# A change to a kernel

A Trainium2 kernel in raw Bass for eight cores. Each change is traced through the code before it is run; then its result is given, and at the end why.

## The inputs

From the reference program:

~~~python
kernel_name = 'mk_adaln_d2_jaxref_r8_2eeb36'
~~~

The reference program's inputs, by name, type and shape, before any split over the cores:

~~~text
L0_attn_x: float32 [16, 512, 128]
L0_attn_Wq: float32 [128, 512]
L0_attn_Wk: float32 [128, 512]
L0_attn_Wv: float32 [128, 512]
L0_attn_Wout: float32 [512, 128]
L0_attn_bout: float32 [128]
L0_ffn_w_gate: float32 [128, 8]
L0_ffn_w_expert: float32 [128, 128]
L0_ffn_b_expert: float32 [128]
L0_c: float32 [16, 128]
L0_wmod: float32 [128, 768]
L1_attn_Wq: float32 [128, 128]
L1_attn_Wk: float32 [128, 128]
L1_attn_Wv: float32 [128, 128]
L1_attn_bias_table: float32 [255, 16]
L1_attn_ln_gamma: float32 [128]
L1_attn_ln_beta: float32 [128]
L1_ffn_w_router: float32 [128, 8]
L1_ffn_w_gating: float32 [128, 8]
L1_ffn_w_gate: float32 [8, 128, 512]
L1_ffn_w_up: float32 [8, 128, 512]
L1_ffn_w_down: float32 [8, 512, 128]
L1_c: float32 [16, 128]
L1_wmod: float32 [128, 768]
~~~

## The kernel

This version passes the check below. Parts that the changes do not touch are left out, as marked.

~~~python
import numpy as np
import concourse.bass as bass
from concourse import mybir
from concourse.alu_op_type import AluOpType as ALU
from contextlib import ExitStack
F32 = mybir.dt.float32
F32R = mybir.dt.float32r
I32 = mybir.dt.int32
ACT = mybir.ActivationFunctionType
X = mybir.AxisListType.X
CORES = 8
BATCHES, S, D = 16, 512, 128
# ... lines 13 to 16 left out
P = 128
NC = S // P
EPS = 1e-5
H0, DH0 = 8, 64
PAIRS = H0 // 2
# ... lines 22 to 25 left out
G, HG = 4, 4
# ... lines 27 to 36 left out
def path_steps(total):
# ... lines 38 to 69 left out
    for s in (("load",), ("init", 0), ("ln", 0), ("lnb", 0), ("init", 1), ("ht", 0), ("scb",),
              ("proj0", 0), ("v0", 0), ("v0", 1), ("gates",), ("xp",)):
        add(0, *s)
    for i in range(4):
        add(0, "max0", 0, i)
    add(0, "proj0", 1)
    add(0, "init", 2)
    add(0, "mt0", 0)
    for k in range(total):
        for p in range(PAIRS):
            maxima, turned = ahead(k, p)
            prev = (k, p - 1) if p else (k - 1, PAIRS - 1)
            for jc in range(NC):
# ... lines 83 to 92 left out
                if k == 0 and (p, jc) in ((1, 0), (2, 0)):
                    add(0, "init", 2 + p)
                if jc == 1 and prev[0] >= 0:
                    add(prev[0], "z0", prev[1])
                if jc == 1 and 0 < PAIRS * k + p <= E1:
                    add(k, "expert", PAIRS * k + p - 1)
# ... lines 99 to 117 left out
        for jc in range(NC):
# ... lines 119 to 166 left out
def mixture_steps(k):
    steps = []
    for n in range(NF + 2):
        if n < NF:
            steps.append((k, ("gu", n)))
        if n >= 2:
            steps.append((k, ("down", n - 2)))
    return steps
UNITS = {"gates", "ht", "v0", "proj0", "max0", "mt0", "sc0", "z0", "out0", "gate0", "pos", "v1", "tv",
         "proj1", "max1", "mt1", "sc1", "d1", "nat", "route", "gu", "count", "full"}
SIDE = {"gates", "mt0", "z0", "out0", "count", "full", "pos"}
# ... lines 178 to 181 left out
        self.path, self.k, self.col = path, k, path.cols[k]
# ... lines 183 to 189 left out
        self.slot, self.before, last, n = {}, {}, [None] * (NU + 1), 0
# ... lines 191 to 203 left out
    def __init__(self, sem, per, early, base=0):
        self.sem, self.per, self.early, self.base = sem, per, early, base
    def at(self, path, batch, n=0):
        assert -self.per <= n < self.per
        if n < 0:
            batch, n = batch - 1, n + self.per
        if batch < 0:
            return self.base
        has = self.early if path.prefix(batch) else self.per
        before = sum(self.early if path.prefix(k) else self.per for k in range(batch))
        return self.base + before + min(n + 1, has)
class Chain:
    def __init__(self, sem):
        self.sem, self.n = sem, 0
# ... lines 218 to 220 left out
def build_program(nc, x, cT, wmod, wqkv0, wout0, bout0, wg0, we0, be0, wqk1, wv1T, table, t_last,
                  gamma, beta, wr1, wgu1, wd1, counted, out):
    ctx = ExitStack()
    with ctx:
        def sb(name, shape, dt=F32):
            return ctx.enter_context(nc.sbuf_tensor(name, shape, dt))
        def sem(name):
            return ctx.enter_context(nc.semaphore(name))
        def signal(name, per, early, base=0):
            return Signal(sem(name), per, early, base)
# ... lines 231 to 243 left out
        wgate = sb("wgate", [P, 2, 2, D])
        ident = sb("ident", [P, P])
# ... lines 246 to 252 stand in the diff
        gam = sb("gam", [P, D])
        bet = sb("bet", [P, D])
# ... lines 255 to 263 left out
        shift = sb("shift", [P, NC])
        nrm = sb("nrm", [P, NC, D])
# ... lines 266 to 279 stand in the diff
        sm3 = sb("sm3", [P, NC, E1])
# ... lines 281 to 287 stand in the diff
        hs = sb("hs", [P, NH, S])
        th = sb("th", [P, 2, S])
# ... lines 290 to 297 stand in the diff
        rz0 = th[:, 0, :]
        rzb = th[:, 1, :]
# ... lines 300 to 316 left out
        ring = [ctx.enter_context(nc.psum_tensor(f"ring{u}", [P, 2, S], F32)) for u in range(NU)]
        O = ctx.enter_context(nc.psum_tensor("O", [P, S], F32))
        side = ctx.enter_context(nc.psum_tensor("Y", [P, 1, S], F32))
# ... lines 320 to 329 left out
        s_rows = sem("selector_rows_written")
        s_ffn = sem("loaded_ffn")
# ... lines 332 to 339 stand in the diff
        s_modc = sem("mod_columns")
# ... lines 341 to 366 left out
        down_ps = signal("down_ps", NF, 0)
# ... lines 368 to 374 stand in the diff
        oc0_up = signal("oc0_up", PAIRS, PAIRS)
# ... lines 376 to 378 left out
        hi1_up = signal("hi1_up", 2 * G, 0)
# ... lines 380 to 385 left out
        gates_up = signal("gates_up", 1, 1)
# ... lines 387 to 393 stand in the diff
        o0_up = signal("o0_up", PAIRS, PAIRS)
# ... lines 395 to 420 left out
        km_up = signal("km_up", HG * G, 0)
        g1_up = signal("g1_up", 1, 0)
        xb_up = signal("xb_up", 1, 0)
# ... lines 424 to 430 stand in the diff
            if k == "gates":
                return gates_up, 0
            if k == "ht":
                return (h32_up[s[1]]), 0
# ... lines 435 to 441 stand in the diff
                return m0_up, s[1]
# ... lines 443 to 475 left out
        def run(eng, parts, chains=()):
            def walk(path, steps):
                for k, step in steps:
                    if step[0] in parts:
                        parts[step[0]](path.batches[k], *step[1:])
            walk(SHORT, SHORT.steps[:JOINED])
            counts = [c.n for c in chains]
            eng.wait_ge(flag_up.sem, flag_up.at(SHORT, EARLY - 1))
            with eng.If(eng.value_load(flag[0:1, 0:1], min_val=0, max_val=1) > 0):
                walk(LONG, LONG.steps[JOINED:])
            with eng.Else():
                for c, n in zip(chains, counts):
                    c.n = n
                walk(SHORT, SHORT.steps[JOINED:])
        def unit(ph, *s):
            return ring[ph.path.slot[ph.k, s]]
# ... lines 492 to 499 left out
        w0_parts = [slice(H0 * DH0 * q, H0 * DH0 * (q + 1)) for q in range(3)]
        def as32(ap):
            return ap.bitcast(F32)
# ... lines 503 to 506 left out
        def _(sp):
            xv = x.rearrange("b (c p) d -> b p c d", p=P)
            ov = out.rearrange("b (c p) d -> b p c d", p=P)
            sp.dma_start(craw, cT).then_inc(s_c, 16)
            sp.dma_start(xin[:, :, :], xv[0]).then_inc(x_in.sem, 16)
            for l in range(2):
                sp.dma_start(rawm.rearrange("p (l k) d -> p l k d", l=2)[:, :, 2 * l:2 * l + 2, :],
                             wmod[:, :, 3 * l:3 * l + 2, :]).then_inc(s_mod, 16)
            sp.dma_start(raw0, wqkv0).then_inc(s_wq, 16)
            for k in range(2):
                sp.dma_start(wgate[:, :, k, :], wmod[:, :, 2 + 3 * k, :]).then_inc(s_wgate, 16)
            sp.dma_start(bo[:, :], bout0.partition_broadcast(P)).then_inc(s_bo, 16)
            def init(ph, n):
                if n == 2:
                    sp.dma_start(raw1, wqk1).then_inc(s_w1, 16)
                    sp.wait_ge(s_tab, 1)
                    sp.dma_start(rawt[:, P:P + TAB], table).then_inc(s_tabx, 16)
                    for dst, src in ((wo[:, :, :], wout0.rearrange("(a p) d -> p a d", p=P)),
# ... lines 525 to 529 left out
                        sp.dma_start(dst, src).then_inc(s_small, 16)
                if n == 4:
                    sp.wait_ge(s_tab, 2)
                    sp.dma_start(tabx, rawt).then_inc(stored.sem, 16)
                    sp.wait_ge(stored.sem, 16)
                    sp.dma_start(biasd[:, :, :], bass.AP(tensor=tabx.tensor, offset=0,
                                                         ap=[[1, P], [384, H1], [1, 2 * P]])).then_inc(s_tabx, 16)
            def expert(ph, e):
                sp.dma_start(wgu[:, e, :, :], wgu1[:, e, :, :]).then_inc(s_ffn, 16)
                sp.dma_start(wd[:, e, :, :], wd1[:, e, :, :]).then_inc(s_ffn, 16)
            def load(ph):
                if ph.k == 0:
                    return
# ... lines 543 to 558 stand in the diff
                        rows = slice(2 * i, 2 * i + 2)
                        sp.wait_ge(fout_up.sem, fout_up.at(ph.path, ph.k, i))
# ... lines 561 to 567 stand in the diff
            pool.memset(upper[:, :], 1.0).then_inc(s_gconst, 1)
            pool.memset(mask[:, :], 1.0).then_inc(s_gconst, 1)
            pool.wait_ge(s_gconst, 3)
            pool.affine_select(out=ident[:, :], in_=ident[:, :], compare_op=ALU.not_equal, fill=1.0,
                               base=0, pattern=[[-1, P]], channel_multiplier=1).then_inc(s_gconst, 1)
            pool.affine_select(out=upper[:, :], in_=upper[:, :], compare_op=ALU.is_ge, fill=0.0,
                               base=0, pattern=[[1, P]], channel_multiplier=-1).then_inc(s_gconst, 1)
            for qd in range(3):
                for lo in (True, False):
                    mk = mask[QR * qd:QR * qd + QR, :]
                    pool.affine_select(out=mk, in_=mk, compare_op=ALU.is_ge, fill=0.0,
                                       base=0 if lo else DH1 - 1, pattern=[[-DH1 if lo else DH1, HG]],
                                       channel_multiplier=1 if lo else -1).then_inc(s_gconst, 1)
                    pool.wait_ge(s_gconst, 6 + 2 * qd + (not lo))
            pool.memset(neghalf[:, :], -0.5).then_inc(s_gconst, 1)
# ... lines 583 to 588 stand in the diff
                if ph.k == 0:
                    pool.wait_ge(s_silu, 2)
                pool.tensor_copy(scb, sT[:, :, ph.col:ph.col + 1].broadcast_to([P, 2, P])).then_inc(scb_up.sem, 1)
            def xp(ph):
# ... lines 593 to 599 left out
                pool.tensor_tensor(xres[:, ph.par, :, :], xin[:, :, :], gbo.unsqueeze(1).broadcast_to([P, NC, D]),
# ... lines 601 to 620 left out
            def v1(ph):
# ... lines 622 to 629 left out
                pool.tensor_tensor(vt.rearrange("p c (h m) -> p c h m", h=H1), V1[:, :, :, 0:DH1],
                                   tlast[:, :].unsqueeze(1).unsqueeze(3).broadcast_to([P, NC, H1, DH1]),
                                   ALU.mult).then_inc(vt_up.sem, 1)
            def tv_step(ph):
# ... lines 634 to 638 left out
                pool.tensor_tensor(xres[:, ph.par, :, :], xres[:, ph.par, :, :],
                                   gbeta.unsqueeze(1).broadcast_to([P, NC, D]), ALU.add
                                   ).then_inc(xb_up.sem, 1)
# ... lines 642 to 649 stand in the diff
            def gu(ph, n):
# ... lines 651 to 657 stand in the diff
                [pool_a])
        @block.scalar
        def _(act):
            ID, EXP, TANH, COPY = ACT.Identity, ACT.Exp, ACT.Tanh, ACT.Copy
            act.wait_ge(s_c, 16)
# ... lines 663 to 680 stand in the diff
                if t == l == 0:
                    act.wait_ge(s_modc, 2)
# ... lines 683 to 693 left out
            def v0(ph, i):
                act.wait_ge(v0_ps.sem, v0_ps.at(ph.path, ph.k, i))
                act.wait_ge(pv0_ps.sem, pv0_ps.at(ph.path, ph.k, -1))
# ... lines 697 to 712 stand in the diff
                if p or t:
                    k, q = (t, p - 1) if p else (t - 1, PAIRS - 1)
                    act.wait_ge(pv0_ps.sem, pv0_ps.at(ph.path, k, NC * q + jc))
                    act.wait_ge(ps0_up.sem, ps0_up.at(ph.path, k, 3 * q + max(jc - 1, 0)))
                act.activation(Pt[:, jc, :, :], unit(ph, "sc0", p, jc)[:, :, :], EXP,
                               scale=SCALE0).then_inc(p0_up.sem, 1)
            def pv0(ph, p, jc):
# ... lines 720 to 725 left out
                act.activation(pairs_out[q % len(pairs_out)], O[:, :], COPY).then_inc(oc0_up.sem, 1)
            def z0(ph, p):
                act.wait_ge(z0_ps.sem, z0_ps.at(ph.path, ph.k, p))
                act.wait_ge(o0_up.sem, o0_up.at(ph.path, ph.k, p - 1))
                act.activation(rz0, unit(ph, "z0", p)[:, 0, :], COPY).then_inc(zc_up.sem, 1)
            def zt_step(ph, p):
                act.wait_ge(rz_up.sem, rz_up.at(ph.path, ph.k, p))
                act.activation(rzb.rearrange("p (b c) -> p b c", c=QR),
                               rzs[:, :].unsqueeze(2).broadcast_to([P, S // QR, QR]), COPY).then_inc(rzb_up.sem, 1)
# ... lines 735 to 737 left out
            def v1(ph):
# ... lines 739 to 745 left out
                u = unit(ph, "v1")
                act.activation(V1[:, :, :, 0:DH1], u[:, 0, :].rearrange("p (c h m) -> p c h m", c=NC, h=H1),
                               COPY).then_inc(v1_up.sem, 1)
            def tv_step(ph):
                act.wait_ge(tv_ps.sem, tv_ps.at(ph.path, ph.k))
                act.activation(tv[1 - ph.first], unit(ph, "tv")[:, 0, 0:D], COPY).then_inc(tv_up.sem, 1)
            def proj1(ph, g):
                t = ph.k
                act.wait_ge(proj1_ps.sem, proj1_ps.at(ph.path, t, g))
# ... lines 755 to 761 stand in the diff
            def sc1(ph, g, jc, hp):
                t, n = ph.k, 2 * (NC * g + jc) + hp
# ... lines 764 to 769 left out
                act.activation(Pt[:, n % 4, :, :], unit(ph, "sc1", g, jc, hp)[:, :, :], EXP,
                               scale=SCALE1).then_inc(p1_up.sem, 1)
            def d1(ph, g):
# ... lines 773 to 776 left out
                act.activation(OT[g % 2][:, 0:S], O[:, :], COPY).then_inc(ot1_up.sem, 1)
                act.wait_ge(d1_ps.sem, d1_ps.at(ph.path, t, g))
                act.activation(OT[g % 2][:, S:S + 2 * P], unit(ph, "d1", g)[:, 0, 2 * P - 1::-1], COPY).then_inc(ot1_up.sem, 1)
# ... lines 780 to 787 left out
            def gu(ph, n):
# ... lines 789 to 792 left out
                act.activation(hs[:, turn(ph, n), :], unit(ph, "gu", n)[:, 1, :], COPY, scale=0.5)
                if n >= 2 or not ph.first:
                    act.wait_ge(hs_up.sem, hs_up.at(ph.path, f, n - 2))
                act.activation(th[:, n % 2, :], unit(ph, "gu", n)[:, 0, :], TANH, scale=0.5).then_inc(th_up.sem, 1)
                for b, m in pieces(ph, n):
                    hi_parts(b, m)
            def hi_parts(ph, m):
# ... lines 800 to 804 left out
                act.activation(ws[:, i, 0, :, :], wgu[:, e, :, q * 256:(q + 1) * 256], COPY
                               ).then_inc(wshi_up.sem, 1)
            run(act, {"init": init, "weights": weights, "lnb": lnb, "ht": ht, "v0": v0, "proj0": proj0, "mt0": mt0, "sc0": sc0,
                    "pv0": pv0, "z0": z0, "zt": zt_step, "gate0": gate0, "v1": v1,
                      "tv": tv_step, "proj1": proj1, "mt1": mt1, "sc1": sc1, "d1": d1, "route": route, "gu": gu})
# ... lines 810 to 823 stand in the diff
                    dve.tensor_copy(modc[:, 0::2, :], mp[:, 0::2, :]).then_inc(s_modc, 1)
                    dve.tensor_scalar(modc[:, 1::2, :], mp[:, 1::2, :], 1.0, None, ALU.add).then_inc(s_modc, 1)
                    for done, q in enumerate(w0_parts, 1):
                        dve.wait_ge(s_whi, done)
                        dve.tensor_tensor(w0[:, 1, q], raw0[:, q], as32(w0[:, 0, q]), ALU.subtract).then_inc(s_w0, 1)
                if n == 3:
                    dve.wait_ge(s_w1, 16)
                    for k in range(2):
                        r = (raw1[:, k, :].rearrange("p (g m) -> p g m", g=G).unsqueeze(2)
                             .broadcast_to([P, G, 3, QR]))
                        dve.tensor_copy(w1[:, 0, k, :, :, :], r).then_inc(s_wsp, 1)
                        dve.wait_ge(s_wsp, 1 + 2 * k)
                        dve.tensor_tensor(w1[:, 1, k, :, :, :], r, as32(w1[:, 0, k, :, :, :]), ALU.subtract
# ... lines 837 to 840 left out
                    dve.tensor_scalar(rawt[:, P:P + TAB], rawt[:, P:P + TAB], t0, None, ALU.subtract
                                      ).then_inc(s_tab, 1)
            A = dve_a
            def gates_step(ph):
                t, n = ph.k, 1 if ph.prefix else 4
                dve.wait_ge(gates_ps.sem, gates_ps.at(ph.path, t))
                gp = unit(ph, "gates")[:, 0, 0:n * D].rearrange("p (k d) -> p k d", k=n)
                g, hv = gates[:, ph.par, 0:n, :], half[:, 0:n, :]
                dve.tensor_scalar(hv, gp, 0.0, 0.5, ALU.is_ge, ALU.subtract).then_inc(A.sem, A.add())
# ... lines 850 to 868 left out
            def lnb(ph, n):
# ... lines 870 to 873 left out
                for c in range(NC):
                    i = dve.tensor_scalar(nrm[:, c, :], src[:, c, :], mv[:, c, 0:1], rstd[:, c:c + 1],
                                          ALU.subtract, ALU.mult)
                i.then_inc(nrm_up[n].sem, 1)
            def ht(ph, l):
                if l == 1:
                    return
                to = hT if l < 3 else fTs[1 - ph.first]
# ... lines 882 to 903 stand in the diff
                dve.wait_ge(zc_up.sem, zc_up.at(ph.path, t, p))
# ... lines 905 to 915 left out
            def wide(g):
                return g.unsqueeze(1).broadcast_to([P, NC, D])
            def out0(ph):
# ... lines 919 to 921 left out
                y = unit(ph, "out0")[:, 0, :].rearrange("p (c d) -> p c d", c=NC)
# ... lines 923 to 927 left out
            def w8(ap):
                return ap.unsqueeze(2).broadcast_to([P, NC, E0])
            def gate0(ph):
                t = ph.k
                dve.wait_ge(gate0_ps.sem, gate0_ps.at(ph.path, t))
                lg = unit(ph, "gate0")[:, 0, 0:NC * E0].rearrange("p (c e) -> p c e", c=NC)
# ... lines 934 to 940 left out
                y = unit(ph, "gate0")[:, 1, :].rearrange("p (c d) -> p c d", c=NC)
                dve.tensor_tensor(nrm[:, :, :], y, wide(gates[:, ph.par, 1, :]), ALU.mult).then_inc(y0_up.sem, 1)
                dve.wait_ge(e0_up.sem, e0_up.at(ph.path, t))
                dve.tensor_reduce(sc4[:, 2, :], sm2[:, :, 0, :], X, ALU.add).then_inc(A.sem, A.add())
                dve.wait_ge(A.sem, A.n)
                dve.reciprocal(sc4[:, 3, :], sc4[:, 2, :]).then_inc(A.sem, A.add())
            def choose(lg, t):
                dve.tensor_reduce(sc4[:, 0, :], lg, X, ALU.max).then_inc(A.sem, A.add())
                dve.wait_ge(A.sem, A.n)
                dve.tensor_tensor(sm[:, :, 0, :], lg, w8(sc4[:, 0, :]), ALU.subtract).then_inc(d0_up.sem, 1)
                dve.wait_ge(d0_up.sem, d0_up.at(*t))
                dve.scalar_tensor_tensor(sm3[:, :, :], sm[:, :, 0, :], 0.0,
                                         rev[:, :].unsqueeze(1).broadcast_to([P, NC, E0]),
                                         ALU.is_equal, ALU.mult).then_inc(A.sem, A.add())
                dve.wait_ge(A.sem, A.n)
                dve.tensor_reduce(sc4[:, 1, :], sm3[:, :, :], X, ALU.max).then_inc(A.sem, A.add())
# ... lines 957 to 959 left out
            def count(ph):
# ... lines 961 to 964 left out
                u = unit(ph, "count")
                choose(u[:, 0, 0:NC * E0].rearrange("p (c e) -> p c e", c=NC), (ph.path, t))
                dve.tensor_reduce(cs[:, 1, :], oh[:, :, :].rearrange("p c e -> p e c"), X, ALU.add).then_inc(A.sem, A.add())
# ... lines 968 to 970 left out
            def full(ph):
                dve.wait_ge(full_ps.sem, full_ps.at(ph.path, ph.k))
                dve.tensor_reduce(sc4[:, 0, 0:1], unit(ph, "full")[:, 0, 0:E0], X, ALU.min).then_inc(A.sem, A.add())
# ... lines 974 to 976 left out
            def pos(ph):
                t, xr = ph.k, xres[:, ph.par, :, :]
                dve.wait_ge(pos_ps.sem, pos_ps.at(ph.path, t))
                ps = unit(ph, "pos")[:, 0, 0:NC * E0].rearrange("p (c e) -> p c e", c=NC)
# ... lines 981 to 984 left out
                dve.tensor_reduce(sc4[:, 4, :], sm3[:, :, :], X, ALU.add).then_inc(A.sem, A.add())
# ... lines 986 to 994 left out
            def proj1(ph, g):
                t = ph.k
                u = unit(ph, "proj1", g)
                dve.wait_ge(hi1_up.sem, hi1_up.at(ph.path, t, 2 * g))
                dve.tensor_tensor(X1[g % 2][32:64, :], u[32:64, 0, :], as32(X1[g % 2][32:64, :]), ALU.subtract
                                  ).then_inc(lo1_up.sem, 1)
                dve.wait_ge(hi1_up.sem, hi1_up.at(ph.path, t, 2 * g + 1))
                dve.tensor_tensor(ks[64:96, :], u[64:96, 1, :], as32(ks[64:96, :]), ALU.subtract
                                  ).then_inc(lo1_up.sem, 1)
            def max1(ph, g, k):
# ... lines 1005 to 1007 left out
                dve.tensor_reduce(nm1[:, g % 2, 2 * half:2 * half + 2, h], unit(ph, "max1", g, k)[:, :, :], X,
                                  ALU.max, negate=True).then_inc(max1_up.sem, 1)
            def nat(ph, g):
                t = ph.k
                dve.wait_ge(nat_ps.sem, nat_ps.at(ph.path, t, g))
                u = unit(ph, "nat", g)
                o = u[:, 0, :].rearrange("p (c q m) -> p c q m", c=NC, q=HG)
                d = u[:, 1, 0:2 * P].rearrange("p (c q m) -> p c q m", c=2, q=HG)
                a = att[:, :, QR * g:QR * g + QR].rearrange("p c (q m) -> p c q m", q=HG)
                dve.reciprocal(rz1[:, :, :], o[:, :, :, DH1]).then_inc(A.sem, A.add())
                dve.wait_ge(A.sem, A.n)
                dve.tensor_tensor(a, o[:, :, :, 0:DH1],
                                  rz1[:, :, :].unsqueeze(3).broadcast_to([P, NC, HG, DH1]), ALU.mult).then_inc(A.sem, A.add())
# ... lines 1021 to 1039 left out
            def route(ph):
                t = ph.k
                dve.wait_ge(route_ps.sem, route_ps.at(ph.path, t))
                lg = unit(ph, "route")[:, 0, 0:NC * 2 * E1].rearrange("p (c k e) -> p (c k) e", c=NC, k=2)
                d = sm[:, :, :, :].rearrange("p c k e -> p (c k) e")
                dve.tensor_reduce(sc4[:, 0:2, :].rearrange("p a c -> p (a c)"), lg, X, ALU.max).then_inc(A.sem, A.add())
                dve.wait_ge(A.sem, A.n)
                dve.tensor_tensor(d, lg, sc4[:, 0:2, :].rearrange("p a c -> p (a c)").unsqueeze(2)
                                  .broadcast_to([P, 2 * NC, E1]), ALU.subtract).then_inc(rt_up.sem, 1)
                dve.wait_ge(er_up.sem, er_up.at(ph.path, t, 1))
                s2 = sc4[:, 2:4, :].rearrange("p a c -> p (a c)")
                dve.tensor_reduce(s2, sm2[:, :, :, :].rearrange("p c k e -> p (c k) e"), X, ALU.add).then_inc(A.sem, A.add())
# ... lines 1052 to 1060 left out
                dve.tensor_reduce(sc4[:, 5, :], sm3[:, :, :], X, ALU.add).then_inc(A.sem, A.add())
# ... lines 1062 to 1067 left out
            def lo_parts(ph, m):
# ... lines 1069 to 1071 left out
                dve.tensor_tensor(ws[:, i, 1, :, :], wgu[:, e, :, q * 256:(q + 1) * 256],
                                   as32(ws[:, i, 0, :, :]), ALU.subtract).then_inc(ws_up.sem, 1)
            def gu(ph, n):
                f = ph.k
                dve.wait_ge(th_up.sem, th_up.at(ph.path, f, n))
                dve.scalar_tensor_tensor(th[:, n % 2, :], th[:, n % 2, :], 1.0, unit(ph, "gu", n)[:, 0, :],
# ... lines 1078 to 1080 left out
            def down(ph, n):
# ... lines 1082 to 1106 left out
                for c in range(NC):
                    i = dve.scalar_tensor_tensor(vt[:, c, :], ys[:, c, :], w[:, c, e:e + 1], gates[:, ph.par, 3, :],
                                                 ALU.mult, ALU.mult)
                    if c % 2:
                        half_out, done = slice(c - 1, c + 1), (last_up if c < NC - 1 else acc_up)
# ... lines 1112 to 1116 left out
            run(dve, {"init": init, "gates": gates_step, "ln": ln, "lnb": lnb, "norm1": norm1, "ht": ht, "proj0": proj0,
                    "max0": max0, "zt": zt_step, "rz0": rz0_step,
                      "out0": out0, "gate0": gate0, "count": count, "full": full, "pos": pos, "proj1": proj1,
                      "max1": max1, "nat": nat, "weights": lo_parts, "post1": post1, "route": route, "gu": gu, "down": down}, [dve_a])
        @block.tensor
        def _(pe):
            def mm(o, lhsT, rhs, start=True, stop=True, **k):
                return pe.matmul(o, lhsT, rhs, start=start, stop=stop, **k)
            pe.wait_ge(s_const, 1)
            for _ in range(WARM):
                mm(O[:, 0:P], ones[:, :], ones[:, :])
            pe.wait_ge(s_silu, 2)
            pe.wait_ge(s_mod, 32)
            mp = side[:, 0, 0:8 * B].rearrange("p (k b) -> p k b", k=8)
            for k in range(8):
# ... lines 1132 to 1138 stand in the diff
                if ph.path.before[use] is not None:
                    k, prev = ph.path.before[use]
# ... lines 1141 to 1143 left out
            def split3(o, w_hi, w_lo, m_hi, m_lo):
                mm(o, w_hi, m_hi, stop=False)
                mm(o, w_lo, m_hi, start=False, stop=False)
                return mm(o, w_hi, m_lo, start=False)
            def gates_step(ph):
# ... lines 1149 to 1152 left out
                if ph.prefix:
                    i = mm(u[:, 0, 0:D], scb[:, 0, :], wgate[:, 0, 0, :])
                else:
                    for l in range(2):
                        i = mm(u[:, 0, 256 * l:256 * l + 256], scb[:, l, :],
                               wgate[:, l, :, :].rearrange("p k d -> p (k d)"))
                i.then_inc(gates_ps.sem, 1)
            def ht(ph, l):
# ... lines 1161 to 1163 left out
                for c in range(NC):
                    i = pe.transpose(u[:, 0, c * P:(c + 1) * P], nrm[:, c, :], ident[:, :])
# ... lines 1166 to 1177 left out
            def proj0(ph, p):
                t = ph.k
                if t == p == 0:
                    pe.wait_ge(s_w0, 2)
                u = claim(ph, "proj0", p)
                pe.wait_ge(hhi_up[0].sem, hhi_up[0].at(ph.path, t))
                cols = [slice(512 * k + 128 * p, 512 * k + 128 * p + 128) for k in range(2)]
                for k in range(2):
                    mm(u[:, k, :], w0[:, 0, cols[k]], hT[:, 0, :], stop=False)
                    mm(u[:, k, :], w0[:, 1, cols[k]], hT[:, 0, :], start=False, stop=False)
                pe.wait_ge(hlo_up[0].sem, hlo_up[0].at(ph.path, t))
                for k in range(2):
                    i = mm(u[:, k, :], w0[:, 0, cols[k]], hT[:, 1, :], start=False)
                i.then_inc(proj0_ps.sem, 1)
# ... lines 1192 to 1222 stand in the diff
                pe.wait_ge(p0_up.sem, p0_up.at(ph.path, t, NC * p + jc))
                if p == 0:
# ... lines 1225 to 1227 left out
                for h in range(2):
                    i = mm(O[64 * h:64 * h + 64, :], V[:, jc, 128 * p + 64 * h:128 * p + 64 * h + 64],
                           Pt[:, jc, h, :], start=jc == 0, stop=jc == NC - 1)
                i.then_inc(pv0_ps.sem, 1)
            def z0(ph, p):
# ... lines 1233 to 1235 left out
                for h in range(2):
                    i = mm(u[64 * h:64 * h + 64, 0, :], ones[:, 0:64], PS[:, h, :])
                i.then_inc(z0_ps.sem, 1)
            def out0(ph):
# ... lines 1240 to 1243 left out
                for p in range(PAIRS):
                    o = pairs_out[(PAIRS * t + p) % len(pairs_out)]
                    pe.wait_ge(o0_up.sem, o0_up.at(ph.path, t, p))
                    for c in range(NC):
                        i = mm(u[:, 0, c * P:(c + 1) * P], o[:, c * P:(c + 1) * P], wo[:, p, :],
# ... lines 1249 to 1251 left out
            def gate0(ph):
# ... lines 1253 to 1255 left out
                for c in range(NC):
                    mm(u[:, 0, c * E0:(c + 1) * E0], h32[:, c * P:(c + 1) * P], wg[:, :])
                for c in range(NC):
                    mm(u[:, 1, c * P:(c + 1) * P], ones[0:1, :], be[0:1, :], stop=False)
                    i = mm(u[:, 1, c * P:(c + 1) * P], h32[:, c * P:(c + 1) * P], we[:, :], start=False)
                i.then_inc(gate0_ps.sem, 1)
            def count(ph):
# ... lines 1263 to 1265 left out
                for c in range(NC):
                    i = mm(u[:, 0, c * E0:(c + 1) * E0], h32[:, c * P:(c + 1) * P], wg[:, :])
                i.then_inc(gate0_ps.sem, 1)
            def full(ph):
                u = claim(ph, "full")
                pe.wait_ge(counts_up.sem, counts_up.at(ph.path, ph.k))
                mm(u[:, 0, 0:E0], ones[:, :], cs[:, 0, :]).then_inc(full_ps.sem, 1)
            def pos(ph):
# ... lines 1274 to 1276 left out
                mm(u[:, 0, 0:NC * E0], upper[:, :], oh[:, :, :].rearrange("p c e -> p (c e)"), stop=False)
                mm(u[:, 0, 0:NC * E0], ones[:, :], cs[:, :, :].rearrange("p c e -> p (c e)"), start=False
                   ).then_inc(pos_ps.sem, 1)
            def v1(ph):
                u = claim(ph, "v1")
                pe.wait_ge(h32_up[2].sem, h32_up[2].at(ph.path, ph.k))
                for c in range(NC):
                    i = mm(u[:, 0, c * P:(c + 1) * P], h32[:, c * P:(c + 1) * P], wv[:, :])
                i.then_inc(v1_ps.sem, 1)
            def tv_step(ph):
                u = claim(ph, "tv")
                pe.wait_ge(vt_up.sem, vt_up.at(ph.path, ph.k))
                for c in range(NC):
                    i = mm(u[:, 0, 0:D], ones[:, :], vt[:, c, :], start=c == 0, stop=c == NC - 1)
                i.then_inc(tv_ps.sem, 1)
            def proj1(ph, g):
# ... lines 1293 to 1299 stand in the diff
                    w_hi = w1[:, 0, k, g, :, :].rearrange("p a m -> p (a m)")
# ... lines 1301 to 1303 left out
            def max1(ph, g, k):
# ... lines 1305 to 1308 left out
                pe.wait_ge(km_up.sem, km_up.at(ph.path, t, HG * g + h))
                for j in range(2):
                    c = 2 * half + j
                    i = mm(u[:, j, :], X1[b][0:96, c * P:(c + 1) * P], K1[b][0:96, h, :])
                i.then_inc(max1_ps.sem, 1)
            def mt1(ph, g):
                u = claim(ph, "mt1", g)
                pe.wait_ge(max1_up.sem, max1_up.at(ph.path, ph.k, 8 * g + 7))
                for c in range(NC):
                    i = pe.transpose(u[0:4, 0, c * P:(c + 1) * P], nm1[:, g % 2, c, :], ident[:, :])
                i.then_inc(mt1_ps.sem, 1)
            def sc1(ph, g, jc, hp):
# ... lines 1321 to 1323 left out
                for i2 in range(2):
                    i = mm(u[:, i2, :], K1[b][:, 2 * hp + i2, jc * P:(jc + 1) * P], X1[b][:, :])
                i.then_inc(sc1_ps.sem, 1)
            def pv1(ph, g, jc):
# ... lines 1328 to 1336 left out
                for h in range(HG):
                    i = mm(O[QR * h:QR * h + QR, :], V1[:, jc, HG * g + h, :], Pt[:, (n + h // 2) % 4, h % 2, :],
                           start=jc == 0, stop=jc == NC - 1)
                i.then_inc(pv1_ps.sem, 1)
            def d1(ph, g):
# ... lines 1342 to 1345 left out
                for h in range(HG):
                    hh = HG * g + h
                    r = slice(QR * h, QR * h + QR)
                    mm(u[r, 0, 0:2 * P], V1[:, 3, hh, :], biasd[:, hh, :], stop=False)
                    i = mm(u[r, 0, P:2 * P], V1[:, 2, hh, :], biasd[:, hh, 0:P], start=False)
                i.then_inc(d1_ps.sem, 1)
            def nat(ph, g):
# ... lines 1353 to 1355 left out
                for c in range(6):
                    i = pe.transpose(u[:, c // NC, (c % NC) * P:(c % NC + 1) * P],
                                     OT[g % 2][:, c * P:(c + 1) * P], ident[:, :])
                i.then_inc(nat_ps.sem, 1)
            def route(ph):
                u = claim(ph, "route")
                pe.wait_ge(h32_up[3].sem, h32_up[3].at(ph.path, ph.k))
                for c in range(NC):
                    i = mm(u[:, 0, 16 * c:16 * c + 16], h32[:, c * P:(c + 1) * P],
# ... lines 1365 to 1377 left out
            def down(ph, n):
# ... lines 1379 to 1388 left out
                for c in range(NC):
                    i = mm(products(ph, e)[:, c, :], hs[:, turn(ph, n), c * P:(c + 1) * P], wd[:, e, fc, :],
                           start=fc == 0 and c == 0, stop=fc == FC - 1 and c == NC - 1, skip_group_check=True)
                i.then_inc(down_ps.sem, 1)
            run(pe, {"gates": gates_step, "ht": ht, "v0": v0, "proj0": proj0, "max0": max0, "mt0": mt0,
                     "sc0": sc0, "pv0": pv0, "z0": z0, "out0": out0, "gate0": gate0, "count": count, "full": full,
                     "pos": pos, "v1": v1, "tv": tv_step, "proj1": proj1, "max1": max1, "mt1": mt1, "sc1": sc1, "pv1": pv1,
                     "d1": d1, "nat": nat, "route": route, "gu": gu, "down": down})
def kernel(L0_attn_x, L0_attn_Wq, L0_attn_Wk, L0_attn_Wv, L0_attn_Wout, L0_attn_bout, L0_ffn_w_gate,
# ... lines 1398 to 1435 left out
    out = nc.dram_tensor("out", (OWN, S, D), F32, kind="ExternalOutput").ap()
# ... lines 1437 to 1439 left out
~~~

## The check

Each version is built for the chip and then run in the instruction-level simulator with its race detector on. The run must end, and the outputs must be finite and agree with the reference within bounds. A version can fail by a data race, a semaphore race, a deadlock, NaN or inf, wrong values, a read of memory that it has not written, or a refusal by the build. The simulator fills memory that was never written with NaN and refuses most reads of bytes that still belong to an earlier tile.

## Change 1, to the kernel above

~~~diff
--- before.py
+++ after.py
@@ -246,7 +246,7 @@
         upper = sb("upper", [P, P])
         ones = sb("ones", [P, P])
         rev = sb("rev", [P, E0])
-        mask = sb("mask", [96, HG])
+        mask = sb("mask", [P, HG])
         neghalf = sb("neghalf", [P, NC])
         sT = sb("sT", [P, 2, B])
         modc = sb("modc", [P, 8, B])
@@ -266,14 +266,17 @@
         h32 = sb("h32", [P, S])
         hT = sb("hT", [P, 2, S], F32R)
         xres = sb("xres", [P, 2, NC, D])
-        qk = sb("qk", [P, 2, 4, 2, S], F32R)
+        qk = sb("qk", [P, 2, 2, 2, S], F32R)
+        mrow = sb("mrow", [P, 2, S], F32R)
+        onesr = sb("onesr", [P, P], F32R)
+        xs = sb("xs", [P, 2, S], F32R)
         V = sb("V", [P, NC, H0 * DH0])
         Pt = sb("Pt", [P, NC, 2, S])
         PS = sb("PS", [P, 2, S])
         oT = sb("oT", [P, PAIRS, S])
         att = sb("att", [P, NC, D])
         rzs = sb("rzs", [P, S // QR])
-        nm0 = sb("nm0", [P, 2, NC, 2])
+        nm0 = sb("nm0", [P, NC, P])
         nm1 = sb("nm1", [P, 2, NC, HG])
         sm = sb("sm", [P, NC, 2, E1])
         sm2 = sb("sm2", [P, NC, 2, E1])
@@ -281,7 +284,7 @@
         sc4 = sb("sc4", [P, 8, NC])
         cs = sb("cs", [P, NC, E0])
         oh = sb("oh", [P, NC, E0])
-        ks = sb("ks", [96, S], F32R)
+        ks = sb("ks", [P, S], F32R)
         rz1 = sb("rz1", [P, NC, HG])
         fT = sb("fT", [P, 2, S], F32R)
         cw = sb("cw", [P, 2, NC, E1])
@@ -290,8 +293,8 @@
         acc = sb("acc", [P, NC, D])
         ws = sb("ws", [P, 2, 2, 2, FF // 2], F32R)
         V1 = V[:, :, :].rearrange("p c (h m) -> p c h m", h=H1)
-        X1 = [qk[:, i, 0, 0, :] for i in range(2)]
-        K1 = [qk[:, i, 2:4, :, :].rearrange("p a b n -> p (a b) n") for i in range(2)]
+        X1 = [xs[:, i, :] for i in range(2)]
+        K1 = [qk[:, i, :, :, :].rearrange("p a b n -> p (a b) n") for i in range(2)]
         OT = [oT[:, 0:2, :].rearrange("p a n -> p (a n)")[:, 0:S + 2 * P],
               oT[:, 2:4, :].rearrange("p a n -> p (a n)")[:, 0:S + 2 * P]]
         pairs_out = [hs[:, 0, :], hs[:, 1, :], oT[:, 2, :], oT[:, 3, :], oT[:, 0, :], oT[:, 1, :]]
@@ -332,8 +335,8 @@
         s_tab = sem("loaded_table")
         s_tabx = sem("table_spread")
         s_const = sem("constants")
+        s_ones0 = sem("rounded_ones")
         s_gconst = sem("pool_constants")
-        s_sel = sem("selector_rows")
         s_th = sem("tanh_c")
         s_silu = sem("silu_c")
         s_pm = sem("mod_products")
@@ -368,7 +371,7 @@
         h32_up = {n: signal(f"h32_up{n}", 1, int(n < 2)) for n in range(4)}
         hhi_up = {n: signal(f"hhi_up{n}", 1, int(n < 2)) for n in (0, 2, 3)}
         v0_up = signal("v0_up", 2, 2)
-        hi0_up = signal("hi0_up", 4 * PAIRS, 4 * PAIRS)
+        hi0_up = signal("hi0_up", PAIRS, PAIRS)
         m0_up = signal("m0_up", PAIRS, PAIRS)
         p0_up = signal("p0_up", NC * PAIRS, NC * PAIRS)
         zc_up = signal("zc_up", PAIRS, PAIRS)
@@ -387,7 +390,7 @@
         ve_up = {n: signal(f"ve_up{n}", 1, int(n < 2)) for n in range(5)}
         nrm_up = {n: signal(f"nrm_up{n}", 1, int(n < 2)) for n in range(5)}
         hlo_up = {n: signal(f"hlo_up{n}", 1, int(n < 2)) for n in (0, 2, 3)}
-        lo0_up = signal("lo0_up", 4 * PAIRS, 4 * PAIRS)
+        lo0_up = signal("lo0_up", PAIRS, PAIRS)
         max0_up = signal("max0_up", 4 * PAIRS, 4 * PAIRS)
         rz_up = signal("rz_up", PAIRS, PAIRS)
         rzb_up = signal("rzb_up", PAIRS, PAIRS)
@@ -424,7 +427,6 @@
         ws_up = signal("ws_up", 2 * E1, 0)
         pool_a = Chain(sem("pool_a"))
         x_in = signal("x_in", 16, 16)
-        dup0 = [[signal(f"dup0_{i}{h}", 32 * PAIRS // 2, 32 * PAIRS // 2) for h in range(2)] for i in range(2)]
         stored = signal("stored", 32, 0, 16)
         def freed_by(s):
             k = s[0]
@@ -435,7 +437,7 @@
             if k == "v0":
                 return v0_up, s[1]
             if k == "proj0":
-                return lo0_up, 4 * s[1] + 3
+                return lo0_up, s[1]
             if k == "max0":
                 return max0_up, 4 * s[1] + s[2]
             if k == "mt0":
@@ -543,16 +545,6 @@
                 sp.wait_ge(nrm_up[0].sem, nrm_up[0].at(ph.path, ph.k - 1))
                 sp.wait_ge(xp_up.sem, xp_up.at(ph.path, ph.k - 1))
                 sp.dma_start(xin[:, :, :], xv[ph.col]).then_inc(x_in.sem, 16)
-            def proj0(ph, p):
-                t, i = ph.k, p % 2
-                for h in range(2):
-                    r, o = (slice(0, 64), slice(64, 128)) if h == 0 else (slice(64, 128), slice(0, 64))
-                    sp.wait_ge(hi0_up.sem, hi0_up.at(ph.path, t, 4 * p + h))
-                    sp.dma_start(as32(qk[0:64, i, 2, h, :]), as32(qk[r, i, 0, h, :])
-                                 ).then_inc(dup0[i][h].sem, 16)
-                    sp.wait_ge(hi0_up.sem, hi0_up.at(ph.path, t, 4 * p + 2 + h))
-                    sp.dma_start(as32(qk[o, i, 1, h, :]), as32(qk[r, i, 1, h, :])
-                                 ).then_inc(dup0[i][h].sem, 16)
             def down(ph, n):
                 if n == NF - 1:
                     for i in range(2):
@@ -561,7 +553,7 @@
                         sp.dma_start(ov[ph.col - BEFORE][:, rows, :], acc[:, rows, :]).then_inc(stored.sem, 16)
                     if ph.last:
                         sp.wait_ge(stored.sem, 16 + 32 * OWN)
-            run(sp, {"init": init, "expert": expert, "load": load, "proj0": proj0, "down": down})
+            run(sp, {"init": init, "expert": expert, "load": load, "down": down})
         @block.gpsimd
         def _(pool):
             pool.memset(ident[:, :], 0.0).then_inc(s_gconst, 1)
@@ -583,6 +575,7 @@
             for e in range(E0):
                 pool.memset(rev[:, e:e + 1], float(E0 - e)).then_inc(s_gconst, 1)
             pool.memset(cs[:, 0, :], 0.0).then_inc(s_gconst, 1)
+            pool.memset(nm0[:, :, :], 0.0).then_inc(s_gconst, 1)
             pool.memset(rawt, 0.0).then_inc(s_tab, 1)
             def scb_step(ph):
                 pool.wait_ge(gates_ps.sem, gates_ps.at(ph.path, ph.k, -1))
@@ -642,8 +635,9 @@
             def proj1(ph, g):
                 t = ph.k
                 pool.wait_ge(lo1_up.sem, lo1_up.at(ph.path, t, 2 * g + 1))
+                pool.wait_ge(s_rows, 3)
                 for h in range(HG):
-                    pool.tensor_scalar(K1[g % 2][0:96, h, :], as32(ks[:, :]), mask[:, h:h + 1], 1.0,
+                    pool.tensor_scalar(K1[g % 2][:, h, :], as32(ks[:, :]), mask[:, h:h + 1], 1.0,
                                        ALU.mult, ALU.mult).then_inc(km_up.sem, 1)
             def post1(ph):
                 ln(ph, 3)
@@ -651,7 +645,7 @@
                 pool.wait_ge(gs_up.sem, gs_up.at(ph.path, ph.k, n))
                 pool.tensor_tensor(hs[:, turn(ph, n), :], hs[:, turn(ph, n), :], th[:, n % 2, :], ALU.mult
                                    ).then_inc(hs_up.sem, 1)
-            pool.wait_ge(s_gconst, 21)
+            pool.wait_ge(s_gconst, 22)
             run(pool, {"scb": scb_step, "xp": xp, "ln": ln,
                     "sum0": sum0, "v1": v1,
                        "tv": tv_step, "proj1": proj1, "post1": post1, "gu": gu},
@@ -663,18 +657,12 @@
             act.activation(cth, craw, TANH, scale=0.5).then_inc(s_th, 1)
             def init(ph, n):
                 if n == 0:
-                    act.wait_ge(s_gconst, 4)
-                    for i in range(2):
-                        act.activation(qk[64:96, i, 3, :, :], ident[64:96, 64:66].unsqueeze(2)
-                                       .broadcast_to([32, 2, S]), COPY).then_inc(s_rows, 1)
+                    act.wait_ge(s_const, 1)
+                    act.activation(onesr[:, :], ones[:, :], COPY).then_inc(s_ones0, 1)
                 if n == 1:
                     act.wait_ge(s_wq, 16)
                     for q in w0_parts:
                         act.activation(w0[:, 0, q], raw0[:, q], COPY).then_inc(s_whi, 1)
-                if n >= 3:
-                    for i in (n - 3,):
-                        act.activation(K1[i][96:128, :, :], ident[96:128, 96:96 + HG].unsqueeze(2)
-                                       .broadcast_to([32, HG, S]), COPY).then_inc(s_rows, 1)
             def ht(ph, l):
                 t, u, col = ph.k, unit(ph, "ht", l), ph.col
                 act.wait_ge(ht_ps[l].sem, ht_ps[l].at(ph.path, t))
@@ -697,16 +685,10 @@
                 act.activation(V[:, 2 * i:2 * i + 2, :], unit(ph, "v0", i)[:, :, :], COPY).then_inc(v0_up.sem, 1)
             def proj0(ph, p):
                 act.wait_ge(proj0_ps.sem, proj0_ps.at(ph.path, ph.k, p))
-                u, i = unit(ph, "proj0", p), p % 2
-                for k in range(2):
-                    for h in range(2):
-                        r = slice(64 * h, 64 * h + 64)
-                        act.activation(qk[r, i, k, h, :], u[r, k, :], COPY).then_inc(hi0_up.sem, 1)
+                act.activation(qk[:, p % 2, 0, :, :], unit(ph, "proj0", p)[:, :, :], COPY).then_inc(hi0_up.sem, 1)
             def mt0(ph, p):
                 act.wait_ge(mt0_ps.sem, mt0_ps.at(ph.path, ph.k, p))
-                u = unit(ph, "mt0", p)
-                act.activation(qk[64:66, p % 2, 2, :, :], u[0:2, 0, :].unsqueeze(1).broadcast_to([2, 2, S]),
-                               COPY).then_inc(m0_up.sem, 1)
+                act.activation(mrow[:, p % 2, :], unit(ph, "mt0", p)[:, 0, :], COPY).then_inc(m0_up.sem, 1)
             def sc0(ph, p, jc):
                 t = ph.k
                 act.wait_ge(sc0_ps.sem, sc0_ps.at(ph.path, t, NC * p + jc))
@@ -755,7 +737,7 @@
                 u = unit(ph, "proj1", g)
                 act.activation(X1[g % 2][0:96, :], u[0:96, 0, :], COPY).then_inc(hi1_up.sem, 1)
                 act.wait_ge(km_up.sem, km_up.at(ph.path, t, HG * g - 1))
-                act.activation(ks[:, :], u[0:96, 1, :], COPY).then_inc(hi1_up.sem, 1)
+                act.activation(ks[0:96, :], u[0:96, 1, :], COPY).then_inc(hi1_up.sem, 1)
             def mt1(ph, g):
                 act.wait_ge(mt1_ps.sem, mt1_ps.at(ph.path, ph.k, g))
                 act.activation(X1[g % 2][96:100, :], unit(ph, "mt1", g)[0:4, 0, :], COPY).then_inc(m1_up.sem, 1)
@@ -810,14 +792,16 @@
         @block.vector
         def _(dve):
             dve.memset(ones[:, :], 1.0).then_inc(s_const, 1)
-            for i in range(2):
-                dve.memset(as32(qk[64:96, i, 2, :, :]), 0.0).then_inc(s_sel, 1)
+            dve.memset(as32(xs[96:128, :, :]), 0.0).then_inc(s_rows, 1)
             def init(ph, n):
                 if n == 0:
                     dve.wait_ge(s_th, 1)
                     dve.scalar_tensor_tensor(cth, cth, 1.0, craw, ALU.add, ALU.mult).then_inc(s_silu, 1)
                     dve.wait_ge(s_silu, 1)
                     dve.tensor_scalar(sT[:, :, :], cth, 0.5, None, ALU.mult).then_inc(s_silu, 1)
+                    dve.memset(as32(ks[96:128, :]), 1.0).then_inc(s_rows, 1)
+                    dve.wait_ge(s_gconst, 4)
+                    dve.tensor_copy(mask[96:128, :], ident[96:128, 96:96 + HG]).then_inc(s_rows, 1)
                 if n == 1:
                     dve.wait_ge(s_pm, 1)
                     mp = side[:, 0, 0:8 * B].rearrange("p (k b) -> p k b", k=8)
@@ -882,22 +866,14 @@
                 dve.wait_ge(h32_up[l].sem, h32_up[l].at(ph.path, ph.k))
                 dve.tensor_tensor(to[:, 1, :], h32[:, :], as32(to[:, 0, :]), ALU.subtract).then_inc(hlo_up[l].sem, 1)
             def proj0(ph, p):
-                t, i = ph.k, p % 2
-                u = unit(ph, "proj0", p)
-                for h in range(2):
-                    r, o = (slice(0, 64), slice(64, 128)) if h == 0 else (slice(64, 128), slice(0, 64))
-                    dve.wait_ge(hi0_up.sem, hi0_up.at(ph.path, t, 4 * p + h))
-                    dve.tensor_tensor(qk[o, i, 0, h, :], u[r, 0, :], as32(qk[r, i, 0, h, :]), ALU.subtract
-                                      ).then_inc(lo0_up.sem, 1)
-                for h in range(2):
-                    r = slice(64 * h, 64 * h + 64)
-                    dve.wait_ge(hi0_up.sem, hi0_up.at(ph.path, t, 4 * p + 2 + h))
-                    dve.tensor_tensor(qk[0:64, i, 3, h, :], u[r, 1, :], as32(qk[r, i, 1, h, :]), ALU.subtract
-                                      ).then_inc(lo0_up.sem, 1)
+                i = p % 2
+                dve.wait_ge(hi0_up.sem, hi0_up.at(ph.path, ph.k, p))
+                dve.tensor_tensor(qk[:, i, 1, :, :], unit(ph, "proj0", p)[:, :, :], as32(qk[:, i, 0, :, :]),
+                                  ALU.subtract).then_inc(lo0_up.sem, 1)
             def max0(ph, p, k):
                 t = ph.k
                 dve.wait_ge(max0_ps.sem, max0_ps.at(ph.path, t, 4 * p + k))
-                dve.tensor_reduce(nm0[:, p % 2, k, :], unit(ph, "max0", p, k)[:, :, :], X,
+                dve.tensor_reduce(nm0[:, k, 0:65:64], unit(ph, "max0", p, k)[:, :, :], X,
                                   ALU.max, negate=True).then_inc(max0_up.sem, 1)
             def zt_step(ph, p):
                 t = ph.k
@@ -1132,7 +1108,7 @@
                 i = mm(mp[:, k, :], rawm[:, k, :], sT[:, k // 4, :])
             i.then_inc(s_pm, 1)
             pe.wait_ge(s_modc, 2)
-            pe.wait_ge(s_gconst, 21)
+            pe.wait_ge(s_gconst, 22)
             pe.wait_ge(s_const, 1)
             def claim(ph, *s):
                 use = ph.k, s
@@ -1192,31 +1168,32 @@
             def max0(ph, p, k):
                 t, b = ph.k, p % 2
                 u = claim(ph, "max0", p, k)
-                pe.wait_ge(hi0_up.sem, hi0_up.at(ph.path, t, 4 * p + 3))
+                pe.wait_ge(hi0_up.sem, hi0_up.at(ph.path, t, p))
                 for h in range(2):
                     r = slice(64 * h, 64 * h + 64)
-                    i = mm(u[:, h, :], qk[r, b, 0, h, k * P:(k + 1) * P], qk[r, b, 1, h, :])
+                    i = mm(u[:, h, :], qk[r, b, 0, 0, k * P:(k + 1) * P], qk[r, b, 0, 1, :])
                 i.then_inc(max0_ps.sem, 1)
             def mt0(ph, p):
                 u = claim(ph, "mt0", p)
                 pe.wait_ge(max0_up.sem, max0_up.at(ph.path, ph.k, 4 * p + 3))
                 for c in range(NC):
-                    i = pe.transpose(u[0:2, 0, c * P:(c + 1) * P], nm0[:, p % 2, c, :], ident[:, :])
+                    i = pe.transpose(u[:, 0, c * P:(c + 1) * P], nm0[:, c, :], ident[:, :])
                 i.then_inc(mt0_ps.sem, 1)
             def sc0(ph, p, jc):
                 t, b = ph.k, p % 2
                 if t == p == jc == 0:
-                    pe.wait_ge(s_sel, 2)
-                    pe.wait_ge(s_rows, 2)
+                    pe.wait_ge(s_ones0, 1)
                 u = claim(ph, "sc0", p, jc)
                 pe.wait_ge(m0_up.sem, m0_up.at(ph.path, t, p))
-                pe.wait_ge(lo0_up.sem, lo0_up.at(ph.path, t, 4 * p + 3))
+                pe.wait_ge(lo0_up.sem, lo0_up.at(ph.path, t, p))
+                c = slice(jc * P, (jc + 1) * P)
+                for kl, ql in ((0, 0), (0, 1), (1, 0)):
+                    for h in range(2):
+                        r = slice(64 * h, 64 * h + 64)
+                        mm(u[:, h, :], qk[r, b, kl, 1, c], qk[r, b, ql, 0, :], start=kl == ql, stop=False)
                 for h in range(2):
-                    pe.wait_ge(dup0[b][h].sem, dup0[b][h].at(ph.path, t, 32 * (p // 2) + 31))
-                for h in range(2):
-                    c = slice(jc * P, (jc + 1) * P)
-                    mm(u[:, h, :], qk[:, b, 1, h, c], qk[:, b, 0, h, :], stop=False)
-                    i = mm(u[:, h, :], qk[0:96, b, 3, h, c], qk[0:96, b, 2, h, :], start=False)
+                    r = slice(64 * h, 64 * h + 64)
+                    i = mm(u[:, h, :], onesr[r, :], mrow[r, b, :], start=False)
                 i.then_inc(sc0_ps.sem, 1)
             def pv0(ph, p, jc):
                 t = ph.k
@@ -1293,7 +1270,6 @@
                 t = ph.k
                 if ph.first and g == 0:
                     pe.wait_ge(s_wsp, 4)
-                    pe.wait_ge(s_rows, 4)
                 u = claim(ph, "proj1", g)
                 pe.wait_ge(hlo_up[2].sem, hlo_up[2].at(ph.path, t))
                 for k in range(2):
~~~

### Trace

1. Hunks in order.
- `mask` goes from 96 to 128 rows.
- `qk` is halved to `[P, 2, 2, 2, S]`. `mrow`, `onesr` and `xs` are new.
- `nm0` becomes `[P, NC, P]` and loses its `p % 2` index.
- `ks` gets 128 rows. `X1` moves to `xs`, and `K1` covers all of `qk[:, i]`.
- `s_sel` and `dup0` go, and `s_ones0` comes. `hi0_up` and `lo0_up` count one per pair, and `freed_by` follows.
- SP loses `proj0`.
- Pool gains a memset of `nm0` (`s_gconst` 22), an `s_rows` wait of 3 and full-height `K1` writes.
- ACT writes `onesr`, one `proj0` copy, `mrow` and `ks[0:96]`.
- DVE zeroes `xs[96:128]`, sets `ks[96:128]` and `mask[96:128]`, and does one subtraction per pair.
- PE reworks `max0`, `mt0` and `sc0`, and drops its `s_rows` waits.

2. Space, bytes per partition. `qk` loses 32768 − 16384 = 16384. Added are `mrow` 4096, `xs` 4096, `onesr` 512 and `nm0` 2048 − 64 = 1984. The net is −5696. `mask` and `ks` keep their free sizes. Five semaphores go and one comes. The views on lines 300 to 316 are left out; whether one names `qk` is not visible.

3. Does `s_gconst` reach 22? Three memsets, two selects (5), six mask selects (11), `neghalf` (12), eight `rev` columns (20; `E0` is 8, since 21 was the old total), `cs` (21), `nm0` (22). Pool and PE both wait for 22. The inner waits `6 + 2 * qd + (not lo)` precede the new memset and keep their meaning.

4. DVE `wait_ge(s_gconst, 4)` before `tensor_copy(mask[96:128, :], ident[96:128, 96:96 + HG])`. Could `upper`'s select supply the 4 before `ident`'s? Pool waits for 3 first, so all memsets, `mask`'s included, are complete. The two selects then run on one queue. The Trainium skill's GPSIMD page has each core finish its share of N before starting N+1, with completion needing all cores, so `ident`'s select completes first. The later mask selects cover rows 0:96 (`QR * qd`, qd 0 to 2), disjoint from 96:128. Pool needs nothing from DVE here, so no cycle forms.

5. `s_rows`: the DVE memset of `xs` gives 1, the `ks` memset 2, the mask copy 3. All come from one queue, and the only printed waiter takes the full 3. DVE's `init(0)` depends on `s_th` and `s_gconst`, both early.

6. `proj0` arithmetic. PE still puts q in `u[:, 0, :]` and k in `u[:, 1, :]`. ACT copies both to `qk[:, i, 0, :, :]`. DVE waits `hi0_up` p, then writes `u − hi` to `qk[:, i, 1, :, :]`, with one PSUM input and one SBUF input, both starting at partition 0. ACT and DVE are ordered on those two banks by `hi0_up`, so no bank collision. The unit is freed by `lo0_up, s[1]`, the last reader. Indices run 0 to 3 with `per` = 4, so the assertion in `at` holds.

7. `max0`: q chunk against k, `qk[r, b, 0, 0, ...]` and `qk[r, b, 0, 1, :]`. Head h sits in rows 64h to 64h+63 and writes bank h of the unit. The two row tiles never write one bank.

8. `sc0`, first trip p=0, jc=0. Pairs (kl, ql): (0,0) has start=True for each h, while (0,1) and (1,0) have start=False. The terms are k_hi·q_hi, k_hi·q_lo and k_lo·q_hi, the same three the old stack and duplicates formed. Heads interleave, but each has its own bank, so one head's `first_mm` cannot clear the other's bits. The last pair of matmuls adds `onesr[r, :]` times `mrow[r, b, :]`, with head h again on its own row tile and bank. `lo0_up` p implies `hi0_up` p, and no duplicate is read, so losing the `dup0` waits leaves no read uncovered. A middle trip (p=2, jc=1) uses b=0 and key columns 128 to 255. The last (p=3, jc=3) uses b=1 and columns 384 to 511.

9. Does `mrow` carry the right rows? `0:65:64` names columns 0 and 64, two elements, matching the reduce result `[P, 2]`. Transposing the 128 columns puts head 0 in row 0 and head 1 in row 64. The other rows come from zeroed columns. The sum over rows 64h to 64h+63 is therefore head h's negated maximum, broadcast over keys. All 128 rows of `u[:, 0, :]` are written before ACT copies them, so no NaN enters.

10. `nm0` has one buffer now. Can DVE `max0(p+1, 0)` overwrite it while PE `mt0(p)` reads? DVE waits `max0_ps` index 4(p+1). If PE issues `mt0(p)` before `max0(p+1, 0)`, matmuls completing in program order put the read first. For p=0 the printed steps show `add(0, "mt0", 0)` before the loop that yields later maxima. For later pairs the placing lines are left out. `sc0(p, 0)` needs `m0_up` p, so `mt0(p)` precedes it, and maxima for p+1 are produced ahead during pass p. The printed lines show no inversion. The Pool memset precedes DVE's first write through PE's wait for 22.

11. `mrow[:, p % 2]` overwritten by `mt0(p)` while `sc0(p-2, 3)` reads? ACT waits `mt0_ps` p. That transpose needs maxima of p, computed during pass p−1, after pass p−2's scores in PE order. `onesr` is written once after `s_const`, and PE waits `s_ones0` at the first `sc0`.

12. `K1` now covers the q and k parts of `qk`. Does Pool trample layer 0? It waits `lo1_up` 2g+1, behind `proj1_ps` g. The old `X1` occupied `qk[:, i, 0, 0, :]`, which held q-hi, and ACT overwrote it on that same `proj1_ps`; so the PE step order already had to place every `sc0` read of buffer i before it. Conversely, any ACT `proj0` write that came after a K1 write would hit K1 bytes on `proj0_ps`. `sc1` reads `X1` and `K1` in the same matmul, and the old ACT write would already have hit `X1` at that moment. No new reader outlives the old one. Pool's own K1 writes precede through `km_up`, then PE.

13. `K1` rows 96:128. `ks` = 1 times mask = ident[96+r, 96+h] gives one only at row 96+h of head h. `X1[96:100]` holds `mt1`'s rows and 100:128 the memset zeros, so `sc1` reads no unwritten byte. ACT's first `mt1` write to `xs[96:100]` follows the memset through `s_rows` 3, `km_up`, `max1`, `mt1_ps`. `ks[0:96]` is rewritten by ACT only after `km_up` HG·g − 1; rows 96:128 are never rewritten. With those rows produced by Pool, PE's dropped `s_rows` 4 wait is replaced by `km_up`. Pool touches no PSUM here.

14. Removed ACT wait on `s_gconst` 4: the printed ACT code no longer reads `ident`. SP's `run` drops the `proj0` key together with its function, and no printed line still names `dup0` or `s_sel`.

15. Weighing. No certain fault is found. The riskiest new access is DVE's write to single-buffered `nm0`, closed by `dve.wait_ge(max0_ps.sem, ...)` plus PE order, partly resting on unprinted step lines. The whole-`qk` K1 is second. The forecast is a pass; a data race on `nm0` would be the likeliest failure.

Verdict before the run: it passes the check (chance of passing: 84 in 100).

### Result

The version passed the check. It also gave the right result on a Trainium2 chip.

## Why change 1 passed

A near version read memory that it had not written, or went out of bounds:

~~~text
RuntimeError: Attempt to read data for sbuf tensor xs (id: 47) accessed memory that's partially uninitialized
~~~

From that version to this one:

~~~diff
--- before.py
+++ after.py
@@ -636,5 +636,5 @@
                 t = ph.k
                 pool.wait_ge(lo1_up.sem, lo1_up.at(ph.path, t, 2 * g + 1))
-                pool.wait_ge(s_rows, 2)
+                pool.wait_ge(s_rows, 3)
                 for h in range(HG):
                     pool.tensor_scalar(K1[g % 2][:, h, :], as32(ks[:, :]), mask[:, h:h + 1], 1.0,
@@ -793,4 +793,5 @@
         def _(dve):
             dve.memset(ones[:, :], 1.0).then_inc(s_const, 1)
+            dve.memset(as32(xs[96:128, :, :]), 0.0).then_inc(s_rows, 1)
             def init(ph, n):
                 if n == 0:
~~~

The easiest place to break is the new home of `X1`. `sc1` reads `X1[b][:, :]`, all 128 partitions of `xs`. ACT writes rows 0:96 in `proj1` and rows 96:100 in `mt1`. Rows 100:128 have one printed writer, `dve.memset(as32(xs[96:128, :, :]), 0.0)`.

The near version lacks that memset and waits for 2 instead of 3. Its message names `xs` as partially uninitialized, which fits rows 100:128. The reader is likely an `sc1` matmul, since `max1` stops at row 96. Zeros in the `K1` rows do not help: the checker fills unwritten memory with NaN and refuses the read. That rule comes from the stated check and the message.

In the kernel before the change, `X1` was `qk[:, i, 0, 0, :]`, whose 128 rows layer 0 had already written (ACT 0:64, DVE 64:128). Moving it to `xs` removed that cover.

The order holds as well. Pool waits `s_rows` 3 before it writes `K1`; PE `max1` waits `km_up`; `mt1` and `sc1` follow on PE. So the zeroing precedes both ACT's write of 96:100 and the full-height read. The values do no harm: rows 100:128 of `K1` are zero, so any finite value in those rows of `xs` adds zero, and the memset's zeros are finite.

The trace in hindsight. Step 13 decided it: it named "100:128 the memset zeros" and followed `s_rows` 3 through `km_up`, `max1` and `mt1_ps`. Step 15 ranked `nm0` as the riskiest access, while the near version broke in `xs`, which step 13 had closed.

Steps 10, 11 and 12 rested on left-out step lines for the order of `mt0`, later maxima, `sc0` and `proj1`; step 2 left open whether a hidden view names `qk`, and step 3 inferred `E0` from the old total. The pass settles the build, the count of 22 and, for the checker's run, those orders.

To carry over. When an operand view moves from a buffer that an earlier phase had filled to a new buffer, list the partitions each reader takes and find a writer, ordered before it, for every one, including rows multiplied by zero.
